# A change to a kernel

A Trainium2 kernel in Tile for eight cores. Each change is traced through the code before it is run; then its result is given, and at the end why.

## The inputs

From the reference program:

~~~python
kernel_name = 'mk_seq_preln_d1_jaxref_r8_508f17'
~~~

The reference program's inputs, by name, type and shape, before any split over the cores:

~~~text
L0_attn_x: bfloat16 [8, 256, 128]
L0_attn_w_attn: bfloat16 [128, 384]
L0_attn_b_attn: bfloat16 [384]
L0_attn_w_proj: bfloat16 [128, 128]
L0_attn_b_proj: bfloat16 [128]
L0_ffn_Wqkv: bfloat16 [6, 128, 3072]
L0_ffn_q_scale: bfloat16 [6, 64]
L0_ffn_k_scale: bfloat16 [6, 64]
L0_ffn_Wo: bfloat16 [6, 1024, 128]
L0_ffn_ln_g: bfloat16 [6, 128]
L0_ffn_ln_b: bfloat16 [6, 128]
L0_ffn_W1: bfloat16 [6, 128, 682]
L0_ffn_b1: bfloat16 [6, 682]
L0_ffn_W2: bfloat16 [6, 341, 128]
L0_ffn_b2: bfloat16 [6, 128]
~~~

## The kernel

This version passes the check below. Parts that the changes do not touch are left out, as marked.

~~~python
import math
import ml_dtypes
import numpy as np
import concourse.bass as bass
from concourse import mybir
F32 = mybir.dt.float32
BF16 = mybir.dt.bfloat16
ALU = mybir.AluOpType
ACTF = mybir.ActivationFunctionType
AX = mybir.AxisListType
L = 6
H = 16
NEG = -1.0e30
LN_SET = "natural_log_exp_and_others"
GELU_SET = "gelu_and_others"
SUM_RANGE = 1.0e30
R_X, R_A, R_BROW, R_WAT, R_SCL, R_VEC, R_ROT, R_W = 2670, 3300, 3150, 3800, 4700, 10200, 5700, 7900
def input_shard_spec():
    return {"L0_attn_x": (("core_a", "core_b", "hbm"), None, None)}
def _consts():
    P = 128
    cols = {}
    groups = {}
    def add(name, arr, grp="b", rows=P):
        arr = np.asarray(arr, np.float32).reshape(rows, -1)
        parts = groups.setdefault(grp, [])
        pos = sum(a.shape[1] for a in parts)
        cols[name] = (grp, pos, arr.shape[1])
        parts.append(arr)
# ... lines 30 to 32 left out
    q = i[None, :]
    add("ident", eye, "a")
    add("causal", np.where(q >= p, 0.0, NEG), "a")
    slopes = 2.0 ** (-(8.0 / H) * np.arange(1, H + 1)) * math.sqrt(8.0)
# ... lines 37 to 40 left out
    ext[1] = np.arange(256)
    qx = np.zeros((6, H, 32))
    qx[0, :, 8] = hi
    qx[0, :, 9] = lo
    qx[1, :, 10] = -hi
    kx = np.zeros((6, H, 32))
    kx[0, :, 10] = 1.0
    kx[1, :, 8] = 1.0
    kx[1, :, 9] = 1.0
    add("ext", ext, "x", 6)
    add("kx", kx, "x", 6)
    add("qx", qx, "x", 6)
    sel = np.zeros((6, L, P))
    for l in range(L):
# ... lines 55 to 58 left out
    add("blk", (i[:, None] // 32 == i[None, :] // 32))
    band = np.where((q - p >= 0) & (q - p <= 32), 0.0, NEG)
    q32 = np.arange(32)[None, :]
    look = np.where(p - 96 - q32 >= 0, 0.0, NEG)
    add("mask", np.concatenate([band, look], 1))
    bandT = np.where((p - q >= 0) & (p - q <= 32), 0.0, NEG)
    lookT = np.where(q32 - p >= 0, 0.0, NEG)
    add("maskT", np.concatenate([bandT, lookT], 1), "s")
    add("causalT", np.where(p >= q, 0.0, NEG), "s")
    t = np.arange(256, dtype=np.float64)
    f = np.arange(32, dtype=np.float64) * 2.0
    ang = t[None, :] / 10000.0 ** (f[:, None] / 64.0)
    base = (f + 0.4 * 64) / (1.4 * 64)
    scl = base[:, None] ** ((t[None, :] - 128) / 16.0)
    tabs = [np.cos(ang) * scl, np.sin(ang) * scl, np.cos(ang) / scl, np.sin(ang) / scl]
    add("rot", np.stack([np.tile(x, (4, 1)) for x in tabs], 1), "r")
    return {g: np.concatenate(a, 1).astype(ml_dtypes.bfloat16) for g, a in groups.items()}, cols
class Buf:
    def __init__(self, make, ptag=None):
        self.make, self.ptag, self._t = make, ptag, None
    @property
    def t(self):
        if self._t is None:
            self._t = self.make()
        return self._t
    def __getitem__(self, k):
        return self.t[k]
class Op:
    __slots__ = ("alts", "eng", "cost", "fn", "deps", "succ", "allocs", "frees", "pe", "table", "prio", "bias", "cls", "left", "ready", "idx", "end")
class Graph:
    CAP = {"qk": 2, "e": 1, "sc": 4, "m": 1}
    BIAS = 4500
    SLACK = 0
    PE_START = 900
    HAM_TICK, HAM_PHASE, HAM_COLS, HAM_FILL = 3413, 8350, 3060, 3300
    FILL_COLS, FILL_GAP = 256, 200
    OFFS = {
        "E00": {0: -789, 1: -1998, 2: 4102, 3: -7590, 4: -789, 5: -2486, 6: -155, 7: 19223, 8: -889, 10: -639, 11: 3371, 12: -789, 13: -1656, 14: 1949, 15: 1262, 16: -789, 18: -1015, 19: -784, 20: -1662, 21: 2121},
# ... lines 97 to 113 left out
    LAT = {"PE": 180, "ACT": 160, "DVE": 150, "POOL": 170, "DMA": 0}
    def __init__(self):
        self.ops, self.wr, self.rd, self.users = [], {}, {}, {}
        self.bias = 0
        self.stage, self.count = "S", 0
        self.cap = dict(self.CAP)
    def op(self, alts, r=(), w=(), table=None, ready=0, pe=None):
        o = Op()
        o.pe = pe
        o.alts, o.table, o.ready = alts, table, ready
        o.eng, o.cost, o.fn = min(alts, key=lambda a: a[1])
        o.bias = self.bias
        o.cls = (self.stage, self.count)
        self.count += 1
        o.idx, o.succ, o.allocs, o.frees = len(self.ops), [], [], []
        deps = {}
        for k in r:
            for p in self.wr.get(k, ()):
                deps[p.idx] = p
        for k in w:
            for p in self.wr.get(k, ()):
                deps[p.idx] = p
            for p in self.rd.get(k, ()):
                deps[p.idx] = p
        for k in r:
            self.rd.setdefault(k, []).append(o)
        for k in w:
            if self.rd.get(k):
                self.rd[k] = []
                self.wr[k] = []
            self.wr.setdefault(k, []).append(o)
        deps.pop(o.idx, None)
        o.deps = list(deps.values())
        for b in {k[0] if isinstance(k, tuple) else k for k in list(r) + list(w)}:
            if isinstance(b, Buf) and b.ptag:
                if b not in self.users:
                    o.allocs.append(b)
                self.users[b] = self.users.get(b, [])
                self.users[b].append(o)
        self.ops.append(o)
        return o
    def at(self, stage):
        self.stage, self.count = stage, 0
    def pe_rate(self, k):
        while len(self.streak) <= k:
            j = len(self.streak)
            self.streak.append(self.streak[j - 1] + 1 if j and self.ticks[j - 1] >= self.HAM_COLS else 0)
        return (0.8333, 0.4167, 0.513)[min(self.streak[k], 2)]
    def pe_run(self, t, cols, weight, fixed):
        t += fixed
        left = cols
        while left > 1e-6:
            k = int((t + self.HAM_PHASE) // self.HAM_TICK)
            rate = self.pe_rate(k)
            c = min(left, ((k + 1) * self.HAM_TICK - self.HAM_PHASE - t) / rate)
            self.ticks[k] += c * weight / cols
            left -= c
            t += c * rate
            if left > 1e-6:
                t = max(t, (k + 1) * self.HAM_TICK - self.HAM_PHASE)
        return t
    def schedule(self, fill=None):
        for o in self.ops:
            for p in o.deps:
                p.succ.append(o)
        for o in reversed(self.ops):
            o.prio = o.cost + max([q.prio + self.LAT[o.eng] for q in o.succ], default=0)
            o.left = len(o.deps)
        for o in self.ops:
            o.prio += o.bias + self.OFFS.get(o.cls[0], {}).get(o.cls[1], 0)
        pending = {b: len(u) for b, u in self.users.items()}
        ofbuf = {}
        for b, u in self.users.items():
            for o in u:
                ofbuf.setdefault(o.idx, []).append(b)
        free = {t: [0] * n for t, n in self.cap.items()}
        held = {}
        ef = {e: 0 for e in self.LAT}
        ef["PE"] = self.PE_START
        self.ticks, self.streak = [0.0] * 400, []
        ready = [o for o in self.ops if o.left == 0]
        locked = None
        order = []
        self.fills = 0
        t_end = 0
        while ready:
            best = None
            for o in ready:
                if locked is not None and o.table in ("ln", "load"):
                    continue
                st = o.ready
                if o.allocs:
                    need = {}
                    for b in o.allocs:
                        need[b.ptag] = need.get(b.ptag, 0) + 1
                    ok = True
                    for t, n in need.items():
                        if len(free[t]) < n:
                            ok = False
                            break
                        st = max(st, sorted(free[t])[n - 1])
                    if not ok:
                        continue
                alt = min(o.alts, key=lambda a: max(st, ef[a[0]]) + a[1])
                st = max(st, ef[alt[0]])
                c = (st, -o.prio, o, alt)
                if best is None:
                    best = st
                    cands = [c]
                else:
                    cands.append(c)
                    best = min(best, st)
            assert best is not None, "schedule stuck"
            st, _, o, alt = min((c for c in cands if c[0] <= best + self.SLACK), key=lambda c: c[1])
            o.eng, o.cost, o.fn = alt
            ready.remove(o)
            for b in o.allocs:
                fl = sorted(free[b.ptag])
                free[b.ptag] = fl[1:]
            if o.pe is not None:
                while fill is not None:
                    t = ef["PE"]
                    k = int((t + self.HAM_PHASE) // self.HAM_TICK)
                    if self.ticks[k] >= self.HAM_FILL:
                        nt = (k + 1) * self.HAM_TICK - self.HAM_PHASE
                        if nt >= st:
                            break
                        ef["PE"] = nt
                        continue
                    if t + self.FILL_COLS * self.pe_rate(k) + self.FILL_GAP > st:
                        break
                    f = Op()
                    f.fn, f.eng = fill, "PE"
                    ef["PE"] = self.pe_run(t, self.FILL_COLS, self.FILL_COLS, 0)
                    f.cost = ef["PE"] - t
                    order.append((t, f))
                    self.fills += 1
                o.cost = self.pe_run(st, *o.pe) - st
            o.end = st + o.cost
            ef[o.eng] = o.end
            t_end = max(t_end, o.end)
            if o.table == "load":
                locked = o
            elif o.table == "gelu":
                locked = None
                o.end = st + 380
            order.append((st, o))
            for b in ofbuf.get(o.idx, ()):
                pending[b] -= 1
                if not pending[b]:
                    free[b.ptag].append(o.end + self.LAT[o.eng])
            for q in o.succ:
                lat = self.LAT[o.eng] if q.eng != o.eng else 130
                if o.eng == q.eng == "PE":
                    lat = 0
                q.ready = max(q.ready, o.end + lat)
                q.left -= 1
                if q.left == 0:
                    ready.append(q)
        assert len(order) == len(self.ops) + self.fills
        self.t_end = t_end
        return order
def kernel(tc, ins, outs):
    nc = tc.nc
    out = outs[0]
    carr, ccols = _consts()
    cdram = {g: nc.inline_tensor(a, name="kconst_" + g) for g, a in carr.items()}
    from contextlib import ExitStack
    with ExitStack() as st:
        cp = st.enter_context(tc.tile_pool(name="const", bufs=1))
        wk = st.enter_context(tc.tile_pool(name="work", bufs=2))
        pools = {t: st.enter_context(tc.psum_pool(name="ps" + t, bufs=n)) for t, n in Graph.CAP.items() if t != "m"}
        mp = st.enter_context(tc.psum_pool(name="psm", bufs=1))
        mbank = mp.tile([128, 512], F32, name="mbank")
        fill = mbank[:, 256:512]
        nc.scalar.preload_act_table_set(LN_SET)
        ctile = {g: cp.tile(list(a.shape), BF16, name="c_" + g) for g, a in carr.items()}
        x_in = cp.tile([128, 2, 128], BF16, name="x_in")
        wat = cp.tile([128, 384], BF16, name="wat")
        brow = cp.tile([1, 384], BF16, name="brow")
        vec = cp.tile([19, 128], BF16, name="vec")
        scl = cp.tile([24, 32], BF16, name="scl")
        wpr = cp.tile([128, 128], BF16, name="wpr")
        b1m = cp.tile([6, 682], BF16, name="b1m")
        cdma = lambda eng, g: eng.dma_start(out=ctile[g][:], in_=cdram[g][:, :])
        warm = cp.tile([128, 512], BF16, name="warm")
        nc.vector.memset(warm[:], 0.0)
        wq0 = cp.tile([128, H, 32], BF16, name="wq0")
        wk0 = cp.tile([128, H, 32], BF16, name="wk0")
        nc.vector.memset(wk0[:], 0.0)
        nc.vector.memset(wq0[:], 0.0)
        v0 = [cp.tile([128, H, 9], BF16, name=f"v0_{u}") for u in range(2)]
        for u in range(2):
            nc.vector.memset(v0[u][:, :, 8:9], 1.0)
        nc.gpsimd.dma_start(out=brow[:], in_=ins["L0_attn_b_attn"][:].unsqueeze(0))
        nc.sync.dma_start(out=x_in[:], in_=ins["L0_attn_x"][0].rearrange("(u p) c -> p u c", p=128))
        cdma(nc.scalar, "x")
        cdma(nc.sync, "a")
# ... lines 312 to 322 left out
        wraw = [cp.tile([128, 2048], BF16, name="wraw", tag="wraw", bufs=2) for l in range(L)]
        wv = [cp.tile([128, 1024], BF16, name=f"wv{l}") for l in range(L)]
        wo = [cp.tile([128, 8, 128], BF16, name=f"wo{l}") for l in range(L)]
        w1 = [cp.tile([128, 682], BF16, name=f"w1_{l}") for l in range(L)]
        w2 = [cp.tile([128, 3, 128], BF16, name=f"w2_{l}") for l in range(L)]
        wqk = [cp.tile([128, 2, 4, 2, 128], BF16, name=f"wqk{l}") for l in range(L)]
# ... lines 329 to 338 left out
        def C(name):
            g, a, n = ccols[name]
            return ctile[g][:, a:a + n]
        ident = C("ident")
        sel = C("sel").rearrange("p (l t) -> p l t", l=L)
        eps = cp.tile([128, 1], F32, name="eps")
        nc.vector.memset(eps[:], 1e-5)
        tiny = cp.tile([128, 1], F32, name="tiny")
        nc.vector.memset(tiny[:], 2.0 ** -60)
        vbuf = [[[cp.tile([128, 8, 65], BF16, name=f"v_{hf}{b}{s}") for s in range(2)] for b in range(2)] for hf in range(2)]
# ... lines 349 to 352 left out
        pbuf = [cp.tile([128, 4, 2, 256], BF16, name=f"pb{i}") for i in range(3)]
        pcount = [0]
        Rall = cp.tile([128, 2 + 2 * L, H], F32, name="Rall")
        x1T = cp.tile([128, 2, 128], F32, name="x1T")
        mine = cp.tile([128, 2, 128], BF16, name="mine")
        cvec = cp.tile([128, 19], F32, name="cvec")
        gcol = lambda l: cvec[:, l:l + 1]
        bcol = lambda l: cvec[:, 6 + l:7 + l]
        b2col = lambda l: cvec[:, 12 + l:13 + l]
        bpcol = cvec[:, 18:19]
        bbf = cp.tile([128, 6], BF16, name="bbf")
        scol = cp.tile([128, 24], F32, name="scol")
        nscol = cp.tile([128, 24], F32, name="nscol")
        OFF = (0, 114, 227)
        def mm(o, lhsT, rhs, start, stop=True):
            return nc.tensor.matmul(o, lhsT, rhs, start=start, stop=stop, skip_group_check=True)
        def rows(r):
            return slice(32 * r, 32 * r + 32)
        tabs = []
        ones = cp.tile([128, 1], BF16, name="ones")
        nc.vector.memset(ones[:], 1.0)
        count = cp.tile([1, 1], mybir.dt.int32, name="count")
        fills = [0]
        def keep_warm():
            mm(fill, warm[:, 0:128], warm[:, 0:256], fills[0] == 0)
            fills[0] += 1
        def network(SAFE):
            G = Graph()
            def P_(tag, dt=F32):
                if tag == "m":
                    return Buf(lambda: mbank, tag)
                return Buf(lambda: pools[tag].tile([128, 512 if dt == F32 else 1024], dt, name=tag, tag=tag), tag)
            def S_(name, shape, dt=BF16, bufs=2, tag=None):
                t = tag or name
                G.cap["s_" + t] = bufs
                return Buf(lambda: wk.tile(shape, dt, name=name, tag=t, bufs=bufs), "s_" + t)
            def a_(n, fn, psum=True, ptr=0):
                return ("ACT", (51 if psum else 93) + 0.833 * n + 93 * ptr, fn)
            def d_(n, fn, mode=1, extra=0):
                return ("DVE", 68 + 1.042 * n / mode + extra, fn)
            def p_(n, fn, per=1.89):
                return ("POOL", 139 + per * n, fn)
            def act(n, fn, r, w, psum=True, ptr=0, table=None):
                G.op([a_(n, fn, psum, ptr)], r, w, table)
            def dve(n, fn, r, w, mode=1, extra=0, ready=0):
                G.op([d_(n, fn, mode, extra)], r, w, ready=ready)
            def pool(cost, fn, r, w, ready=0):
                G.op([("POOL", cost, fn)], r, w, ready=ready)
            def pe(cols, n, fn, r, w, ready=0, weight=None, fixed=30):
                G.op([("PE", 0.65 * cols + fixed, fn)], r, w, ready=ready, pe=(cols, cols if weight is None else weight, fixed))
            def tt(n, o, x, y, op, r, w):
                G.op([d_(n, lambda: nc.vector.tensor_tensor(o(), x(), y(), op), 2), p_(n, lambda: nc.gpsimd.tensor_tensor(o(), x(), y(), op))], r, w)
            def cpy(n, o, x, r, w, mode=1):
                G.op([d_(n, lambda: nc.vector.tensor_copy(o(), x()), mode), a_(n * (2 if mode == 2 else 1), lambda: nc.scalar.copy(o(), x()))], r, w)
            if not SAFE:
                vp = P_("e", BF16)
                pe(128, 1, lambda: nc.tensor.transpose(vp[:, 0:19], vec[:], ident[0:19, 0:19]), [], [vp], ready=R_VEC)
                dve(19, lambda: nc.vector.tensor_copy(cvec[:], vp[:, 0:19]), [vp], ["cvec"])
                dve(6, lambda: nc.vector.tensor_copy(bbf[:], vp[:, 6:12]), [vp], ["bbf"])
                sclx = S_("sclx", [24, 4, 32], bufs=1)
                dve(128, lambda: nc.vector.tensor_copy(sclx[:], scl[:, :].unsqueeze(1).to_broadcast([24, 4, 32])), [], [sclx], ready=R_SCL)
                sp = P_("m")
                pe(24, 1, lambda: mm(sp[:, 0:24], sclx[:], ident[0:24, 0:24], True), [sclx], [sp])
                dve(24, lambda: nc.vector.tensor_scalar_mul(scol[:], sp[:, 0:24], 2.0 ** 20), [sp], ["scol"])
                dve(24, lambda: nc.vector.tensor_scalar_mul(nscol[:], sp[:, 0:24], -(2.0 ** 20)), [sp], ["nscol"])
            hd = lambda a, d=8: a.rearrange("p (h d) -> p h d", d=d)
            qx, kx = hd(C("qx"), 32), hd(C("kx"), 32)
            if not SAFE:
                dve(128, lambda: nc.vector.tensor_copy(wk0[:, :, 0:8], hd(wat[:, 128:256])), [], ["wk0"], 4, ready=R_WAT)
                dve(128, lambda: nc.vector.tensor_copy(wq0[:, :, 0:8], hd(wat[:, 0:128])), [], ["wq0"], 4, ready=R_WAT)
                dve(128, lambda: nc.vector.tensor_copy(kx[0:1, :, 0:8], hd(brow[0:1, 128:256])), [], ["kx"], 4, ready=R_BROW)
                dve(128, lambda: nc.vector.tensor_copy(qx[0:1, :, 0:8], hd(brow[0:1, 0:128])), [], ["qx"], 4, ready=R_BROW)
            xnT = S_("xnT", [128, 2, 128], bufs=1)
            x0T = S_("x0T", [128, 2, 128], F32, bufs=1)
            tp0 = P_("e", BF16)
            for u in range(2):
                def ln0(u=u, tp=tp0):
                    st6 = S_("st6", [128, 6], F32)
                    mv = S_("mv", [128, 2], F32)
                    lv = S_("lv0", [128, 1], F32)
                    rs = S_("rs0", [128, 1], F32)
                    xn = S_("xn0", [128, 128])
                    dve(128, lambda: nc.vector.bn_stats(st6[:], x_in[:, u, :]), [], [st6], ready=R_X)
                    dve(6, lambda: nc.vector.bn_aggr(mv[:], st6[:]), [st6], [mv])
                    act(1, lambda: nc.scalar.activation(lv[:], mv[:, 1:2], ACTF.Ln, bias=eps[:]), [mv], [lv], False, 1, "ln")
                    act(1, lambda: nc.scalar.activation(rs[:], lv[:], ACTF.Exp, scale=-0.5), [lv], [rs], False, 0, "ln")
                    dve(128, lambda: nc.vector.tensor_scalar(xn[:], x_in[:, u, :], mv[:, 0:1], rs[:], ALU.subtract, ALU.mult), [mv, rs], [xn], 4, 130)
                    c0 = 256 * u
                    pe(128, 1, lambda: nc.tensor.transpose(tp[:, c0 + 128:c0 + 256], x_in[:, u, :], ident), [(tp, 0, 1)] if u else [], [(tp, u, 1)], ready=R_A)
                    pe(128, 1, lambda: nc.tensor.transpose(tp[:, c0:c0 + 128], xn[:], ident), [xn, (tp, 0, 1)], [(tp, u, 0)])
                    cpy(128, lambda: xnT[:, u, :], lambda: tp[:, c0:c0 + 128], [(tp, u, 0)], [(xnT, u)])
                    act(128, lambda: nc.scalar.copy(x0T[:, u, :], tp[:, c0 + 128:c0 + 256]), [(tp, u, 1)], [(x0T, u)])
                ln0()
            q0 = S_("q0", [128, 4, 256], bufs=6, tag="rt")
            k0 = S_("k0", [128, 4, 256], bufs=6, tag="rt")
            for w, wn, x_, xk, dst in ((wk0, "wk0", kx, "kx", k0), (wq0, "wq0", qx, "qx", q0)):
                for gp in range(2):
                    def proj0(w=w, wn=wn, x_=x_, xk=xk, dst=dst, gp=gp):
                        pt = P_("e" if xk == "qx" and gp else "qk")
                        def f0():
                            for j in range(2):
                                g = gp * 2 + j
                                mm(pt[:, j * 256:(j + 1) * 256], x_[0:2, 4 * g:4 * g + 4, :], C("ext")[0:2, :], j == 0)
                        pe(512, 2, f0, [xk] + ([(xnT, 0), (xnT, 1)] if xk == "qx" and gp else []), [(pt, 1)], weight=128)
                        def f():
                            for j in range(2):
                                g = gp * 2 + j
                                mm(pt[:, j * 256:(j + 1) * 256], w[:, 4 * g:4 * g + 4, :], xnT[:].rearrange("p u t -> p (u t)"), False)
                        pe(512, 2, f, [(xnT, 0), (xnT, 1), wn, (pt, 1)], [pt])
                        dv = lambda: dst[:, 2 * gp:2 * gp + 2, :]
                        sv = lambda: pt[:].rearrange("p (j t) -> p j t", j=2)
                        cpy(512, dv, sv, [pt], [(dst, gp)])
                    proj0()
            qk0keys = [(q0, 0), (q0, 1), (k0, 0), (k0, 1)]
            for u in range(2):
                def val0(u=u):
                    vt = v0[u]
                    pt = P_("e")
                    def f():
                        mm(pt[:, 0:128], xnT[:, u, :], wat[:, 256:384], True)
                        mm(pt[:, 0:128], sel[0:1, 0, :], brow[0:1, 256:384], False)
                    pe(256, 2, f, [(xnT, u)], [pt])
                    dve(128, lambda: nc.vector.tensor_copy(vt[:, :, 0:8], hd(pt[:, 0:128])), [pt], [("v0", u)])
                val0()
            p0 = {}
            def blk0(tb, sb, a, b, mask, neg):
                scs = [P_("sc") for r in range(4)]
                dg = sb == tb
                if dg:
                    for p_ in scs:
                        def f0(p_=p_):
                            mm(p_[:].rearrange("p (g t) -> p g t", g=4), ident, C(mask).unsqueeze(1).to_broadcast([128, 4, 128]), True)
                        pe(512, 1, f0, [neg] if neg else [], [(p_, 1)], ready=R_A)
                def f():
                    for g in range(4):
                        for r in range(4):
                            lo, ro = (sb, tb) if a is k0 else (tb, sb)
                            mm(scs[r][:, g * 128:(g + 1) * 128], a[rows(r), g, lo * 128:lo * 128 + 128], b[rows(r), g, ro * 128:ro * 128 + 128], (not dg) and g == 0)
                    if neg is not None:
                        for g in range(4):
                            for r in range(4):
                                mm(scs[r][:, g * 128:(g + 1) * 128], neg[:, r, g:g + 1].to_broadcast([128, 128]), ident, False)
                pe(512, 16, f, qk0keys + ([neg] if neg else []) + ([(p_, 1) for p_ in scs] if dg else []), scs, fixed=60)
                return scs
            for tb in range(2):
                G.bias = 0 if tb else G.BIAS
                neg = None
                if SAFE:
                    neg = S_("nm0", [128, 4, 4])
                    mx = [S_("mx0", [128, 4, 4], F32, 4) for _ in range(tb + 1)]
                    for sb in range(tb + 1):
                        scs = blk0(tb, sb, q0, k0, "causalT", None)
                        for r in range(4):
                            dve(512, lambda r=r, m=mx[sb], sc=scs[r]: nc.vector.tensor_reduce(m[:, r, :], sc[:].rearrange("p (g t) -> p g t", g=4), axis=AX.X, op=ALU.max), [scs[r]], [(mx[sb], r)])
                    ks = [(m, r) for m in mx for r in range(4)]
                    if tb:
                        dve(16, lambda mx=mx: nc.vector.tensor_max(mx[0][:], mx[0][:], mx[1][:]), ks, ks[0:4])
                    dve(16, lambda mx=mx, neg=neg: nc.vector.tensor_scalar_mul(neg[:], mx[0][:], -1.0), ks, [neg])
                for sb in range(tb + 1):
# ... lines 512 to 514 left out
                    for r in range(4):
                        act(512, lambda r=r, pp=pp, sc=scs[r]: nc.scalar.activation(pp[:, r], sc[:].rearrange("p (g t) -> p g t", g=4), ACTF.Exp, scale=1.0 / math.sqrt(8.0)), [scs[r]], [(("P", pi), r)], table="ln")
                    p0[tb, sb] = pp
            x1b = []
            for tb in range(2):
                G.bias = 0 if tb else G.BIAS
                def av0(tb=tb):
                    av = P_("e")
                    avv = lambda: av[:, 0:144].rearrange("p (h d) -> p h d", d=9)
                    rd = []
                    for sb in range(tb + 1):
                        rd += [(("P", tb + sb), r) for r in range(4)] + [("v0", sb)]
                    def f():
                        first = True
                        for sb in range(tb + 1):
                            for h in range(H):
                                g, r = divmod(h, 4)
                                mm(avv()[:, h, :], p0[tb, sb][:, r, g, :], v0[sb][:, h, :], first)
                                first = False
# ... lines 534 to 537 left out
                    dve(128, lambda: nc.vector.tensor_tensor(hd(at[:]), avv()[:, :, 0:8], rc.unsqueeze(2).to_broadcast([128, H, 8]), ALU.mult), [av, ("R", tb)], [at])
                    tp = P_("e", BF16)
                    pe(128, 1, lambda: nc.tensor.transpose(tp[:, 0:128], at[:], ident), [at], [tp])
                    aT0 = S_("aT0", [128, 128])
                    dve(128, lambda: nc.vector.tensor_copy(aT0[:], tp[:, 0:128]), [tp], [aT0])
                    yp = P_("m")
                    pe(128, 1, lambda: mm(yp[:, 0:128], wpr[:], aT0[:], True), [aT0], [yp])
                    x1b.append(S_("x1b", [128, 128]))
                    b = x1b[tb]
                    dve(128, lambda: nc.vector.scalar_tensor_tensor(b[:], yp[:, 0:128], bpcol, x0T[:, tb, :], ALU.add, ALU.add), [yp, "cvec", (x0T, tb)], [b], 1, 65)
                    dve(128, lambda: nc.vector.scalar_tensor_tensor(x1T[:, tb, :], yp[:, 0:128], bpcol, x0T[:, tb, :], ALU.add, ALU.add), [yp, "cvec", (x0T, tb)], [("x1T", tb)], 1, 65)
                av0()
            G.bias = 0
            rot0 = C("rot").rearrange("p (k t) -> p k t", k=4)
            for l in range(L if not SAFE else 0):
                t1 = cp.tile([128, 2, 2, 256], BF16, name=f"tab1_{l}", tag=f"tab1_{l}")
                t2 = cp.tile([128, 2, 2, 256], BF16, name=f"tab2_{l}", tag=f"tab2_{l}")
                tabs.append((t1, t2))
                for qk in (1, 0):
                    for ab in range(2):
                        j = qk * 12 + l * 2 + ab
                        for t_, c_, nm in ((t1, scol, "t1"), (t2, scol if ab == 0 else nscol, "t2")):
                            o_ = lambda t_=t_, qk=qk, ab=ab: t_[:, qk, ab, :]
                            i_ = lambda nm=nm, qk=qk: rot0[:, 2 * qk + (nm == "t2"), :]
                            G.op([d_(256, lambda o_=o_, i_=i_, c_=c_, j=j: nc.vector.tensor_scalar_mul(o_(), i_(), c_[:, j:j + 1]), 4, 65), ("POOL", 894, lambda o_=o_, i_=i_, c_=c_, j=j: nc.gpsimd.tensor_scalar_mul(o_(), i_(), c_[:, j:j + 1]))], ["scol", "nscol"], [(nm, l, qk)], ready=R_ROT)
                if True:
                    for qk in (1, 0):
                        for ab in range(2):
                            def perm(l=l, qk=qk, ab=ab):
                                src = wraw[l][:, qk * 1024:(qk + 1) * 1024].rearrange("p (g r a f) -> p a g r f", r=4, a=2, f=32)[:, ab]
                                nc.gpsimd.tensor_copy(wqk[l][:, qk, :, ab, :].rearrange("p g (r f) -> p g r f", f=32), src)
                            pool(550, perm, [], [("wqk", l, qk)], ready=R_W + 4800 * l)
            def center_norm(src):
                pt = P_("m")
                sq = S_("lnsq", [128, 128])
                lv = S_("lnlv", [128, 128], F32)
                rs = S_("lnrs", [128, 128], F32)
                pe(128, 1, lambda: mm(pt[:, 0:128], C("center"), src[:], True), [src, (src, "c")], [(pt, 0)])
                act(128, lambda: nc.scalar.activation(sq[:], pt[:, 0:128], ACTF.Square), [(pt, 0)], [sq])
                pe(128, 1, lambda: mm(pt[:, 128:256], C("mean"), sq[:], True), [sq], [(pt, 1)])
                act(128, lambda: nc.scalar.activation(lv[:], pt[:, 128:256], ACTF.Ln, bias=eps[:]), [(pt, 1)], [lv], True, 1, "ln")
                act(128, lambda: nc.scalar.activation(rs[:], lv[:], ACTF.Exp, scale=-0.5), [lv], [rs], False, 0, "ln")
                return pt, rs
            def fix_xs(xs, hf, xprev, after):
                if hf == 0:
                    pool(30, lambda: nc.gpsimd.memset(xs[64:128, 0:1], 0.0), [after], [(xs, "c")])
                else:
                    pool(130, lambda: nc.gpsimd.tensor_copy(xs[64:128, 0:1], xprev[64:128, 127:128]), [xprev, after], [(xs, "c")])
            for pi in range(3):
# ... lines 587 to 589 left out
            for hf in range(2):
                G.bias = 0 if hf else G.BIAS
                def ln1(hf=hf):
                    b = x1b[hf]
                    xc, rs = center_norm(b)
                    xt = S_("xT", [128, 128], F32, 8)
                    s_ = S_("xs", [128, 128], bufs=8)
                    dve(128, lambda: nc.vector.tensor_tensor(s_[64:128, 1:128], xc[64:128, 0:127], rs[64:128, 0:127], ALU.mult), [(xc, 0), rs], [s_])
                    dve(128, lambda: nc.vector.tensor_tensor(s_[0:64, :], xc[0:64, 0:128], rs[0:64, :], ALU.mult), [(xc, 0), rs], [s_])
                    dve(128, lambda: nc.vector.tensor_tensor(xt[:], xc[:, 0:128], rs[:], ALU.mult), [(xc, 0), rs], [xt])
                    fix_xs(s_, hf, xT[0], ("x1T", hf))
                    xT[hf], xs[hf] = xt, s_
                ln1()
            def E(o, s):
                l, hf = o.l, o.hf
                G.at("E%d%d" % (hf, s))
                qr = S_("qr", [128, 2, 512], bufs=3)
                sq = S_("sq", [128, 2, 512], bufs=3)
                rt = S_("rt", [128, 2, 2, 256], bufs=6)
                ru = S_("ru", [128, 2, 2, 256], bufs=2)
                p1 = S_("p1", [128, 2, 2, 256])
                p2 = S_("p2", [128, 2, 2, 256])
# ... lines 612 to 617 left out
                for qk in (1, 0):
                    def half(qk=qk):
                        pt = P_("qk")
                        def f():
                            for ab in range(2):
                                for g in range(2):
                                    c = (ab * 2 + g) * 128
                                    mm(pt[:, c:c + 128], wqk[l][:, qk, 2 * s + g, ab, :], o.xs[:], ab == 0 and g == 0)
                        pe(512, 4, f, [o.xs, (o.xs, "c"), ("wqk", l, qk)], [pt])
                        cpy(512, lambda: qr[:, qk, :], lambda: pt[:], [pt], [(qr, qk)])
                        q_ = lambda: qr[:, qk, :]
                        sq_ = lambda: sq[:, qk, :]
# ... lines 630 to 636 left out
                    half()
                vp = P_("qk")
                pe(512, 1, lambda: mm(vp[:], o.xs[:], wv[l][:, s * 512:(s + 1) * 512], True), [o.xs, (o.xs, "c")], [vp])
                cpy(512, lambda: vt[:, :, 0:64], lambda: vp[:].rearrange("p (h d) -> p h d", d=64), [vp], [("v", hf, l % 2, s)])
                n2 = P_("e")
                def f():
                    for qk in range(2):
                        for ab in range(2):
                            mm(n2[:, qk * 256:qk * 256 + 256], C("blk"), sq[:, qk, ab * 256:ab * 256 + 256], qk == 0 and ab == 0)
                pe(1024, 4, f, [(sq, 0), (sq, 1)], [n2])
                act(512, lambda: nc.scalar.activation(lv[:], n2[:], ACTF.Ln, scale=2.0 ** 40, bias=tiny[:]), [n2], [lv], True, 1, "ln")
                act(512, lambda: nc.scalar.activation(rb[:].rearrange("p a b -> p (a b)"), lv[:], ACTF.Exp, scale=-0.5), [lv], [rb], False, 0, "ln")
                dve(512, lambda: nc.vector.tensor_scalar_min(rb[:], rb[:], 1e12 * 2.0 ** -20), [rb], [rb], 4)
                for qk in range(2):
                    tt(512, lambda qk=qk: rt[:, qk], lambda qk=qk: ru[:, qk], lambda qk=qk: rb[:, qk].unsqueeze(1).to_broadcast([128, 2, 256]), ALU.mult, [rb, (ru, qk, 0), (ru, qk, 1)], [(rt, qk)])
                o.rot[s], o.v[s] = rt, (vt, ("v", hf, l % 2, s))
            def qv_(r, ab, g, t, qk, n=128, o=0):
                return t[rows(r), qk, ab, g * 128 + o:g * 128 + o + n]
            def scores(o, s, rp, qk, mask, nm):
                hf = o.hf
                W = 160 if hf else 128
                rt = o.rot[s]
                pr = o.prev.rot[s] if hf else None
                scs = [P_("sc") for r in range(2)]
                rd = [(rt, 0), (rt, 1)] + ([(pr, 1)] if hf else []) + ([nm] if nm else [])
                def f():
                    for i in range(2):
                        r = 2 * rp + i
                        mm(scs[i][:, 0:2 * W].rearrange("p (g t) -> p g t", g=2), ident, C(mask)[:, 0:W].unsqueeze(1).to_broadcast([128, 2, W]), True)
                        if nm is not None:
                            for g in range(2):
                                nb = nm[:, r, g:g + 1].to_broadcast([128, 128])
                                mm(scs[i][:, g * W:g * W + 128], nb, ident, False)
                                if hf:
                                    mm(scs[i][:, g * W + 128:g * W + 160], nb, ident[:, 0:32], False)
                    for ab in range(2):
                        for g in range(2):
                            for i in range(2):
                                r = 2 * rp + i
                                if qk:
                                    mm(scs[i][:, g * W:g * W + 128], qv_(r, ab, g, rt, 1), qv_(r, ab, g, rt, 0), False)
                                    if hf:
                                        mm(scs[i][:, g * W + 128:g * W + 160], qv_(r, ab, g, pr, 1), qv_(r, ab, g, rt, 0, 32), False)
                                else:
                                    mm(scs[i][:, g * W:g * W + 128], qv_(r, ab, g, rt, 0), qv_(r, ab, g, rt, 1), False)
                                    if hf:
                                        mm(scs[i][:, g * W + 128:g * W + 160], qv_(r, ab, g, rt, 0), qv_(r, ab, g, pr, 1, 32, 96), False)
                pe(8 * W, 10, f, rd, scs, weight=6 * W, fixed=120)
                return scs, W
            def M(o, s):
# ... lines 687 to 701 left out
                else:
                    P = S_("PA", [128, 4, 2, 128], bufs=2)
# ... lines 704 to 718 left out
                        def f():
                            for g in range(2):
                                for i in range(2):
                                    r = 2 * rp + i
                                    mm(avv()[:, 2 * g + i, :], P[:, r, g, 0:128], vt[:, 4 * g + r, :], g + i == 0)
                            if hf:
                                for g in range(2):
                                    for i in range(2):
                                        r = 2 * rp + i
                                        mm(avv()[:, 2 * g + i, :], P[:, r, g, 128:256], o.prev.v[s][0][:, 4 * g + r, :], False)
# ... lines 729 to 737 left out
                def f():
                    for i in range(4):
                        nc.tensor.transpose(tp[:, i * 128:(i + 1) * 128], at[:, i * 128:(i + 1) * 128], ident)
# ... lines 741 to 746 left out
                def f():
                    for c in range(8):
                        mm(y[:, 0:128], wo[l][:, c, :], o.aT[:, c, :], c == 0)
# ... lines 750 to 761 left out
            def Fst(o):
# ... lines 763 to 767 left out
                for which, pt in ((1, ga), (0, aa)):
                    def f(pt=pt, which=which):
                        for k in range(3):
                            c = which * 341 + OFF[k]
                            w = pt[0:114, k * 128:(k + 1) * 128]
                            mm(w, b1m[0:6, c:c + 114], sel[:, l, :], k == 0)
                            mm(w, w1[l][:, c:c + 114], bbf[:, l:l + 1].to_broadcast([128, 128]), False)
                    pe(768, 6, f, ["bbf", (pt, 1)], [(pt, 0)])
                for which, pt in ((1, ga), (0, aa)):
                    def f(pt=pt, which=which):
                        for k in range(3):
                            c = which * 341 + OFF[k]
                            mm(pt[0:114, k * 128:(k + 1) * 128], w1[l][:, c:c + 114], o.xg[:], False)
# ... lines 781 to 783 left out
                def f():
                    nc.scalar.activation(gl[0:114, :], ga[0:114, 0:384], ACTF.Gelu)
                    nc.scalar.preload_act_table_set(LN_SET)
# ... lines 787 to 789 left out
                def f2():
                    for k in range(3):
                        mm(y[:, 0:128], w2[l][0:114, k, :], hh[0:114, k * 128:(k + 1) * 128], k == 0)
# ... lines 793 to 822 left out
            for l in range(L):
                A = half(l, 0, xT[0], xs[0], None)
                B = half(l, 1, xT[1], xs[1], A)
# ... lines 826 to 828 left out
                def fin(hf=hf):
                    fb = S_("fb", [128, 128])
                    dve(128, lambda: nc.vector.tensor_tensor(fb[:], xT[hf][:], x1T[:, hf, :], ALU.add), [xT[hf], ("x1T", hf)], [fb])
                    tp = P_("e", BF16)
                    pr_ = slice(64 * hf, 64 * hf + 64)
                    def f():
                        for u in range(2):
                            nc.tensor.transpose(tp[pr_, u * 128:u * 128 + 128], fb[:].rearrange("p (t u) -> p u t", u=2)[:, u], ident)
                    pe(256, 2, f, [fb], [tp])
                    cpy(256, lambda: mine[pr_, :, :], lambda: tp[pr_, 0:256].rearrange("p (u c) -> p u c", u=2), [tp], [("mine", hf)])
# ... lines 839 to 863 left out
        every = cp.tile([128, 8, 256], BF16, name="every", tag="wraw", bufs=2)
# ... lines 865 to 871 left out
~~~

## The check

Each version is built for the chip and then run in the instruction-level simulator with its race detector on. The run must end, and the outputs must be finite and agree with the reference within bounds. A version can fail by a data race, a semaphore race, a deadlock, NaN or inf, wrong values, a read of memory that it has not written, or a refusal by the build. The simulator fills memory that was never written with NaN and refuses most reads of bytes that still belong to an earlier tile. Tile gives a tile its slot at its first write; tiles of one tag take their slots in the order in which the code first writes them, while other ready work may be reordered; a deadlock over slots is found when the kernel is built. The race detector takes semaphore waits and drains, with what follows from them, as order. Queue order serves between TensorE's matmuls and transposes, except in the row-tile case below; on another engine it does not order a compute instruction's write after an earlier compute instruction's read, whatever the distance. It also counts as data races, when nothing orders them, two engines on one PSUM bank and 32-partition quadrant, reads included; two matmuls from different row tiles of one tiling mode into one bank and quadrant; and two Pool instructions in which different Q7 cores both read or both write the same 16 partitions, the cores being counted from each operand's start partition. A wait on an engine's compute instruction covers its earlier compute instructions. Most reads of SBUF or PSUM bytes last written under another tensor's name are refused, padding included.

## Change 1, to the kernel above

~~~diff
--- before.py
+++ after.py
@@ -74,8 +74,8 @@
     add("rot", np.stack([np.tile(x, (4, 1)) for x in tabs], 1), "r")
     return {g: np.concatenate(a, 1).astype(ml_dtypes.bfloat16) for g, a in groups.items()}, cols
 class Buf:
-    def __init__(self, make, ptag=None):
-        self.make, self.ptag, self._t = make, ptag, None
+    def __init__(self, make, ptag=None, dt=None):
+        self.make, self.ptag, self.dt, self._t = make, ptag, dt, None
     @property
     def t(self):
         if self._t is None:
@@ -193,6 +193,7 @@
         self.ticks, self.streak = [0.0] * 400, []
         ready = [o for o in self.ops if o.left == 0]
         locked = None
+        live = set()
         order = []
         self.fills = 0
         t_end = 0
@@ -202,6 +203,7 @@
                 if locked is not None and o.table in ("ln", "load"):
                     continue
                 st = o.ready
+                o.allocs = [b for b in ofbuf.get(o.idx, ()) if b not in live]
                 if o.allocs:
                     need = {}
                     for b in o.allocs:
@@ -227,23 +229,26 @@
             st, _, o, alt = min((c for c in cands if c[0] <= best + self.SLACK), key=lambda c: c[1])
             o.eng, o.cost, o.fn = alt
             ready.remove(o)
+            fa = 0
+            live.update(o.allocs)
             for b in o.allocs:
                 fl = sorted(free[b.ptag])
+                fa = max(fa, fl[0])
                 free[b.ptag] = fl[1:]
             if o.pe is not None:
-                while fill is not None:
-                    t = ef["PE"]
+                while fill is not None and o.allocs:
+                    t = max(ef["PE"], fa)
                     k = int((t + self.HAM_PHASE) // self.HAM_TICK)
                     if self.ticks[k] >= self.HAM_FILL:
                         nt = (k + 1) * self.HAM_TICK - self.HAM_PHASE
                         if nt >= st:
                             break
-                        ef["PE"] = nt
+                        fa = nt
                         continue
                     if t + self.FILL_COLS * self.pe_rate(k) + self.FILL_GAP > st:
                         break
                     f = Op()
-                    f.fn, f.eng = fill, "PE"
+                    f.fn, f.eng = fill(o.allocs[-1]), "PE"
                     ef["PE"] = self.pe_run(t, self.FILL_COLS, self.FILL_COLS, 0)
                     f.cost = ef["PE"] - t
                     order.append((t, f))
@@ -282,10 +287,7 @@
     with ExitStack() as st:
         cp = st.enter_context(tc.tile_pool(name="const", bufs=1))
         wk = st.enter_context(tc.tile_pool(name="work", bufs=2))
-        pools = {t: st.enter_context(tc.psum_pool(name="ps" + t, bufs=n)) for t, n in Graph.CAP.items() if t != "m"}
-        mp = st.enter_context(tc.psum_pool(name="psm", bufs=1))
-        mbank = mp.tile([128, 512], F32, name="mbank")
-        fill = mbank[:, 256:512]
+        pools = {t: st.enter_context(tc.psum_pool(name="ps" + t, bufs=n)) for t, n in Graph.CAP.items()}
         nc.scalar.preload_act_table_set(LN_SET)
         ctile = {g: cp.tile(list(a.shape), BF16, name="c_" + g) for g, a in carr.items()}
         x_in = cp.tile([128, 2, 128], BF16, name="x_in")
@@ -372,16 +374,18 @@
         ones = cp.tile([128, 1], BF16, name="ones")
         nc.vector.memset(ones[:], 1.0)
         count = cp.tile([1, 1], mybir.dt.int32, name="count")
-        fills = [0]
-        def keep_warm():
-            mm(fill, warm[:, 0:128], warm[:, 0:256], fills[0] == 0)
-            fills[0] += 1
+        def keep_warm(b):
+            def f():
+                if b.dt == F32:
+                    mm(b[:, 0:256], warm[:, 0:128], warm[:, 0:256], True)
+                else:
+                    for i in range(2):
+                        nc.tensor.transpose(b[:, i * 128:i * 128 + 128], warm[:, 0:128], ident)
+            return f
         def network(SAFE):
             G = Graph()
             def P_(tag, dt=F32):
-                if tag == "m":
-                    return Buf(lambda: mbank, tag)
-                return Buf(lambda: pools[tag].tile([128, 512 if dt == F32 else 1024], dt, name=tag, tag=tag), tag)
+                return Buf(lambda: pools[tag].tile([128, 512 if dt == F32 else 1024], dt, name=tag, tag=tag), tag, dt)
             def S_(name, shape, dt=BF16, bufs=2, tag=None):
                 t = tag or name
                 G.cap["s_" + t] = bufs
@@ -405,7 +409,7 @@
             def cpy(n, o, x, r, w, mode=1):
                 G.op([d_(n, lambda: nc.vector.tensor_copy(o(), x()), mode), a_(n * (2 if mode == 2 else 1), lambda: nc.scalar.copy(o(), x()))], r, w)
             if not SAFE:
-                vp = P_("e", BF16)
+                vp = P_("m", BF16)
                 pe(128, 1, lambda: nc.tensor.transpose(vp[:, 0:19], vec[:], ident[0:19, 0:19]), [], [vp], ready=R_VEC)
                 dve(19, lambda: nc.vector.tensor_copy(cvec[:], vp[:, 0:19]), [vp], ["cvec"])
                 dve(6, lambda: nc.vector.tensor_copy(bbf[:], vp[:, 6:12]), [vp], ["bbf"])
@@ -424,9 +428,8 @@
                 dve(128, lambda: nc.vector.tensor_copy(qx[0:1, :, 0:8], hd(brow[0:1, 0:128])), [], ["qx"], 4, ready=R_BROW)
             xnT = S_("xnT", [128, 2, 128], bufs=1)
             x0T = S_("x0T", [128, 2, 128], F32, bufs=1)
-            tp0 = P_("e", BF16)
             for u in range(2):
-                def ln0(u=u, tp=tp0):
+                def ln0(u=u):
                     st6 = S_("st6", [128, 6], F32)
                     mv = S_("mv", [128, 2], F32)
                     lv = S_("lv0", [128, 1], F32)
@@ -437,23 +440,23 @@
                     act(1, lambda: nc.scalar.activation(lv[:], mv[:, 1:2], ACTF.Ln, bias=eps[:]), [mv], [lv], False, 1, "ln")
                     act(1, lambda: nc.scalar.activation(rs[:], lv[:], ACTF.Exp, scale=-0.5), [lv], [rs], False, 0, "ln")
                     dve(128, lambda: nc.vector.tensor_scalar(xn[:], x_in[:, u, :], mv[:, 0:1], rs[:], ALU.subtract, ALU.mult), [mv, rs], [xn], 4, 130)
-                    c0 = 256 * u
-                    pe(128, 1, lambda: nc.tensor.transpose(tp[:, c0 + 128:c0 + 256], x_in[:, u, :], ident), [(tp, 0, 1)] if u else [], [(tp, u, 1)], ready=R_A)
-                    pe(128, 1, lambda: nc.tensor.transpose(tp[:, c0:c0 + 128], xn[:], ident), [xn, (tp, 0, 1)], [(tp, u, 0)])
-                    cpy(128, lambda: xnT[:, u, :], lambda: tp[:, c0:c0 + 128], [(tp, u, 0)], [(xnT, u)])
-                    act(128, lambda: nc.scalar.copy(x0T[:, u, :], tp[:, c0 + 128:c0 + 256]), [(tp, u, 1)], [(x0T, u)])
+                    tp = P_("e" if u else "m", BF16)
+                    pe(128, 1, lambda: nc.tensor.transpose(tp[:, 128:256], x_in[:, u, :], ident), [], [(tp, 1)], ready=R_A)
+                    pe(128, 1, lambda: nc.tensor.transpose(tp[:, 0:128], xn[:], ident), [xn, (tp, 1)], [(tp, 0)])
+                    cpy(128, lambda: xnT[:, u, :], lambda: tp[:, 0:128], [(tp, 0)], [(xnT, u)])
+                    act(128, lambda: nc.scalar.copy(x0T[:, u, :], tp[:, 128:256]), [(tp, 1)], [(x0T, u)])
                 ln0()
             q0 = S_("q0", [128, 4, 256], bufs=6, tag="rt")
             k0 = S_("k0", [128, 4, 256], bufs=6, tag="rt")
             for w, wn, x_, xk, dst in ((wk0, "wk0", kx, "kx", k0), (wq0, "wq0", qx, "qx", q0)):
                 for gp in range(2):
                     def proj0(w=w, wn=wn, x_=x_, xk=xk, dst=dst, gp=gp):
-                        pt = P_("e" if xk == "qx" and gp else "qk")
+                        pt = P_("qk" if xk == "kx" else "e" if gp else "m")
                         def f0():
                             for j in range(2):
                                 g = gp * 2 + j
                                 mm(pt[:, j * 256:(j + 1) * 256], x_[0:2, 4 * g:4 * g + 4, :], C("ext")[0:2, :], j == 0)
-                        pe(512, 2, f0, [xk] + ([(xnT, 0), (xnT, 1)] if xk == "qx" and gp else []), [(pt, 1)], weight=128)
+                        pe(512, 2, f0, [xk] + ([(xnT, gp)] if xk == "qx" else []), [(pt, 1)], weight=128)
                         def f():
                             for j in range(2):
                                 g = gp * 2 + j
~~~

### Trace

1. The hunks in order, without judgement.
 - `Buf` gains a field `dt`.
 - `schedule` gains `live`. It recomputes `o.allocs` from `ofbuf` on every trip and keeps `fa`, the latest free time among the slots taken.
 - The filler loop runs only where the PE op allocates, and it emits `fill(o.allocs[-1])`.
 - `mbank`, its pool and `fill = mbank[:, 256:512]` go. Tag "m" becomes an ordinary PSUM pool of one slot.
 - `keep_warm(b)` returns a closure that writes columns 0:256 of `b`.
 - `P_` makes a fresh tile for "m" and passes `dt`.
 - `vp` moves from "e" to "m".
 - `tp0` (one "e" tile for both u) becomes "m" for u=0 and "e" for u=1, at columns 0:256.
 - `proj0` for `qx`, gp=0 moves from "qk" to "m", and its `f0` depends on `(xnT, gp)`.

2. PSUM space. `CAP` gives qk 2, e 1, sc 4, m 1, so 8 banks of 2 KiB. The old total was 7 plus `mbank`, which is also 8, so the total stays at the whole of PSUM. An F32 tile of 512 and a BF16 tile of 1024 elements are each one bank.

3. Is `allocs` right when it is recomputed? `ofbuf` maps an op to every tagged buffer it uses; `live` holds those whose first op has been scheduled. The first scheduled user takes the slot. The last one frees it, because `pending[b]` counts every user, at `o.end + LAT`. A new tile's op therefore starts later than every access of the old one. Appending or sorting by start time gives the same relation. The call to `schedule` and the emission loop are left out.

4. Can a filler take a slot too early? `t = max(ef["PE"], fa)`, and `fa` is the maximum over the slots taken. For a four-tile `blk0` op off the diagonal, four times are popped and `fa` is the last of them. The filler is placed at or after that, so it follows all earlier readers in the code. Its write makes the tile at `b[:, 0:256]` through `Buf.t`, and Tile then orders it behind the release. The loop moves `fa` to `nt`, which only grows, and breaks when `nt >= st`; it ends.

5. Could `o.allocs[-1]` be an SBUF buffer, whose `dt` is None? A PE op's SBUF operands (`xnT`, `xn`, `sclx`, `aT0`, `sq`, `o.xs`) are declared reads with a writer that must already be scheduled, so they are live. Only PSUM outputs remain. The printed PE ops bear this out.

6. Does the filler leave bits or data behind? On F32 it issues `mm(..., True)` with zeros, which sets has_written on columns 0:256. The Trainium skill's PSUM page says a first matmul with the start flag clears the bits of the whole bank on the written quadrants.
 - `proj0`: j=0 starts; j=1 finds clear bits and overwrites.
 - `blk0` diagonal: the mask starts. Off the diagonal, `(not dg) and g == 0` starts in each of the four tiles, and g=1..3 overwrite.
 - `scores` starts with the mask over 0:2W. `n2` starts at qk=0, ab=0; `avv` at g+i=0; `y` at c=0; `yp`, `sp`, `vp` of `E` and `center_norm` at once.
 - `Fst` starts at k=0 with 114 columns, which is all four quadrants by rounding.
 
 Each chain begins afresh, so the zeros are lost. BF16 tiles receive only transposes, which overwrite.

7. Is the BF16 filler legal? It transposes `warm[:, 0:128]` with `ident`, both BF16, into a BF16 tile, in unit step and even length, so every pair is an aligned word. `warm` is set by `memset` and `ident` arrives by `cdma(nc.sync, "a")`. An early filler may wait for that load in reality, which costs time but reads nothing unwritten.

8. Row tiles. A K=128 filler goes into `scs[3]`, then K=32 matmuls at rows 96:128 go into the same bank. Is that the forbidden pair? The check names different row tiles of one tiling mode; full-array and 32-row are two modes. The diagonal path already puts the K=128 `ident` mask ahead of the same 32-row matmuls. Each `r` keeps its own bank.

9. Does the split `tp` race? For u=0, PE writes 128:256, then 0:128 after `(tp, 1)`. ACT reads 128:256 and DVE or ACT reads 0:128. These are one bank under two or three engines, and Tile serializes same-bank accesses of two engines within a tensor. No key now links u=0 and u=1, but they sit in different banks.

10. Hold and wait over "m" and "e" at the start. `qx` gp=0 takes "m" only after `(xnT, 0)`, so after `tp` u=0 has been through its copy. It then needs `(xnT, 1)`, produced through "e". `qx` gp=1 takes "e" only after `(xnT, 1)` and may then need `(xnT, 0)` through "m". For a cycle, "m" would have to be held by something waiting on "e". Gp=0 cannot be that, as it already implies `(xnT, 0)`. `sp` waits only on its two DVE reads, `vp` likewise. `val0` in "e" needs only `xnT` of its own u. Both `kx` projections hold "qk", which `tp` never asks for. No cycle here.

11. `yp` holds "m" and is freed by ops that read `"cvec"`; `"cvec"` is written from `vp`, now also in "m". If `yp` allocates first, nothing frees "m" and the assertion "schedule stuck" fires. So which is first? `vp` is ready at 10200. For `yp`, tb=0: `bn_stats` from 2670 ends near 2870, `bn_aggr` near 3075, Ln 3410, Exp 3640, `xn` 4030, transpose 4310, copy 4700; u=1 ends near 5000. Four `f` matmuls of 512 columns, even warm at 243 ns, end after 6000; the copy takes at least 477 plus latencies, about 6900. Scores reach about 7400. Four Exps on ACT, 477 each, end about 9300, with latency 9480. Then come `av`, the reciprocal, `at`, a transpose and `aT0`, each with about 150 to 200 of latency: beyond 10500 on the fastest reading, about 12000 cold. `vp` starts near 10200, when `qx` gp=0 has long released "m" and `center_norm` cannot have begun, since it needs `x1b`. `vp` wins, with a margin of several hundred ns in a deterministic model. In the SAFE network `"cvec"` has no writer, so that wait does not exist there.

12. Is "m" touched by an op that does not declare it? With a real tile this could come after `schedule` has counted the slot free. `center_norm` declares `(pt, 0)` and `(pt, 1)`; `ln1` lists `(xc, 0)` in all three uses; `sp` and `yp` are listed. Uses in `Fst`, `Wst` and other left-out lines cannot be examined, nor whether they name `mbank`; nothing printed does.

13. Does `(xnT, gp)` as a dependency change data? `f0` uses only `x_` and `ext`; `f` still requires both halves and `(pt, 1)`. The key merely delays the allocation.

14. Weighing. No printed line gives a certain fault. The most delicate point is `yp` against `vp` in the single "m" slot, closed by `R_VEC` at 10200 against the four-Exp chain. The riskiest new access is the filler's write into a tile about to be used, closed by `fa` for its place and by the starting matmul of each chain for its value. The remaining doubt lies in slot accounting inside the left-out stages. The forecast is that the version will pass.

Verdict before the run: it passes the check (chance of passing: 77 in 100).

### Result

The version passed the check.

## Why change 1 passed

A near version deadlocked:

~~~text
concourse.bass_interp.DeadlockException: Deadlock detected!
Tile ru_839 (needed by I-840, InstTensorTensor from kernel.py::405) is waiting for a slot of tag 'ru' (without tag= or offset=, a tile's tag is its name) of pool 'work' (bufs=2); all of that tag's slots are held by ru_714, ru_806.
Tile rb_874 (needed by I-875, InstActivation from kernel.py::648) is waiting for a slot of tag 'rb' (without tag= or offset=, a tile's tag is its name) of pool 'work' (bufs=2); all of that tag's slots are held by rb_712, rb_829.
If the tiles on a line above must be live at the same time, raise bufs= for their tag or give some of them another tag.
[cut]
~~~

From that version to this one:

~~~diff
--- before.py
+++ after.py
@@ -194,4 +194,5 @@
         ready = [o for o in self.ops if o.left == 0]
         locked = None
+        live = set()
         order = []
         self.fills = 0
@@ -203,4 +204,5 @@
                     continue
                 st = o.ready
+                o.allocs = [b for b in ofbuf.get(o.idx, ()) if b not in live]
                 if o.allocs:
                     need = {}
@@ -229,4 +231,5 @@
             ready.remove(o)
             fa = 0
+            live.update(o.allocs)
             for b in o.allocs:
                 fl = sorted(free[b.ptag])
~~~

The change could most easily break in the scheduler's slot accounting. From the code, `op()` charges a buffer's slot to its first user in program order (`if b not in self.users`). Keyed parts of one tile, such as `(ru, qk, 0)` and `(ru, qk, 1)`, carry no dependency on each other, so another user may be scheduled first. With the static list that op starts without taking a slot from `free`, although its write is the tile's first and Tile demands a slot there.

Here `o.allocs = [b for b in ofbuf.get(o.idx, ()) if b not in live]` and `live.update(o.allocs)` charge whichever user comes first in the schedule.

The near version lacks exactly these lines. Its message shows a third tile, `ru_839`, wanted by a TensorTensor while `ru_714` and `ru_806` hold both slots, and `rb_874` wanted while `rb_712` and `rb_829` hold theirs. The final `tt` reads `rb` and `ru`, so the two shortages can close a cycle. Likely `ru` is where the uncharged start occurred; its writing lines are left out, and no run isolates the exact order.

The kernel before the change had the same static list and passed, likely because its order put the first user first; moved fillers, banks and dependencies can change that order. The deciding rule, a slot at first write in code order, is the check's.

On a chip. No chip run of this version is shown, and a pass in the simulator leaves that open.

The trace in hindsight. Step 3 decided it: "The first scheduled user takes the slot" is the line that matters, but the step did not show how the static list fails, and step 14 ranked other places as riskier.

Step 10, "Gp=0 cannot be that", is false: its `f` holds "m" and needs `(xnT, 1)`, produced through "e". No cycle follows because the gp=1 holder of "e" already has `(xnT, 1)`.

Step 13, "The key merely delays the allocation", is false for gp=1: it required both halves before and now only `(xnT, 1)`.

Step 8 says the filler goes into `scs[3]`, but `op()` walks a set of buffers, so the code does not fix which of the four tiles is `o.allocs[-1]`; the step's argument holds for any of them.

Step 11 estimated u=1 and the later chain; the result settles that the build was not stuck, and step 12's doubt about left-out uses of "m". Step 3's accounting rested partly on an unseen `schedule` call.

To carry over. When a list scheduler models Tile's slots and a change moves its order, check that a slot is charged to the first user actually scheduled, especially where one tile has several writers that do not depend on each other.
